# A change to a kernel

A Trainium2 kernel in raw Bass. Each change is traced through the code before it is run; then its result is given, and at the end why.

## The inputs

From the reference program:

~~~python
kernel_name = 'mk_flamingo_gated_d2_seqx_r8_5a30d8'
~~~

The reference program's inputs, by name, type and shape:

~~~text
x: float32 [4, 256, 256]
ctx_2048: float32 [4, 256, 256]
g_xattn: float32 [2]
g_ffn: float32 [2]
L0_xattn_Wq: float32 [256, 256]
L0_xattn_bq: float32 [256]
L0_xattn_Wkv: float32 [256, 512]
L0_xattn_bkv: float32 [512]
L0_xattn_Wp: float32 [256, 256]
L0_xattn_bp: float32 [256]
L0_ffn_router_weight: float32 [32, 256]
L0_ffn_e_bias: float32 [32]
L0_ffn_Wg: float32 [32, 176, 256]
L0_ffn_Wu: float32 [32, 176, 256]
L0_ffn_Wd: float32 [32, 256, 176]
L0_ffn_sWg: float32 [352, 256]
L0_ffn_sWu: float32 [352, 256]
L0_ffn_sWd: float32 [256, 352]
L1_ffn_gate_w: float32 [256, 32]
L1_ffn_wg: float32 [32, 256, 96]
L1_ffn_wu: float32 [32, 256, 96]
L1_ffn_wd: float32 [32, 96, 256]
L1_ffn_sg: float32 [256, 192]
L1_ffn_su: float32 [256, 192]
L1_ffn_sd: float32 [192, 256]
~~~

## The kernel

This version passes the check below. Parts that the changes do not touch are left out, as marked.

~~~python
from contextlib import ExitStack
import concourse.bass as bass
from concourse import mybir
F32 = mybir.dt.float32
F16 = mybir.dt.float16
BF16 = mybir.dt.bfloat16
I32 = mybir.dt.int32
U32 = mybir.dt.uint32
ALU = mybir.AluOpType
ACT = mybir.ActivationFunctionType
AX = mybir.AxisListType
P = 128
T = 1024
NT = T // P
# ... lines 15 to 41 left out
TOP = (8, 6)
BLOCKS = tuple((T * k + EXPERTS * (P - 1)) // P for k in TOP)
# ... lines 44 to 55 left out
def build(nc, a):
    ctx = ExitStack()
    with ctx:
# ... lines 59 to 91 left out
        stats = sb("stats", [P, NT, 6])
        mv = sb("mv", [P, NT, 2])
        rstd = sb("rstd", [P, NT])
# ... lines 95 to 138 left out
        before = sb("before", [P, P])
# ... lines 140 to 143 left out
        y_dram = [nc.dram_tensor(f"y_dram{i}", (T * TOP[i] + Y_RING * P, D), F32, kind="Internal").ap() for i in range(2)]
# ... lines 145 to 199 left out
        def norm_stats(dve, step, t, done, n=2):
            for i in range(t, t + n):
                last = dve.bn_stats(stats[:, i, :], x[:, i, :])
            step(last)
            for i in range(t, t + n):
                last = dve.bn_aggr(mv[:, i, :], stats[:, i, :])
            last.then_inc(done, 1)
        def norm_rstd(pool, step, t, turn, stats_ready, done, spread=1.0, n=2):
            at = slice(t, t + n)
            pool.wait_ge(stats_ready, turn + 1)
            pool.tensor_scalar(shift[:, at], mv[:, at, 0], -1.0, None, ALU.mult)
            step(pool.tensor_scalar(rstd[:, at], mv[:, at, 1], spread, spread * EPS, ALU.mult, ALU.add))
            step(pool.tensor_tensor(rstd[:, at], rstd[:, at], half[:, at], ALU.pow))
            pool.tensor_tensor(shift[:, at], shift[:, at], rstd[:, at], ALU.mult).then_inc(done, 1)
        def norm_apply(act, t, turn, rstd_ready, done, n=2):
            act.wait_ge(rstd_ready, turn + 1)
            for i in range(t, t + n):
                act.activation(xn[:, i, :], x[:, i, :], ACT.Identity, bias=shift[:, i:i + 1],
                               scale=rstd[:, i:i + 1]).then_inc(done, 1)
        c1 = {n: sem("c1_" + n) for n in (
            "dve", "pool", "ident", "stats", "rstd", "xn", "k_ps", "k_sb", "v_ps", "v_sb", "x_ps", "x_sb", "q_ps", "q_sb",
# ... lines 221 to 245 left out
        with nc.Block() as block:
# ... lines 247 to 267 left out
            def _(pool):
# ... lines 269 to 277 left out
                for u in range(NT // 2):
                    norm_rstd(pool, step, 2 * u, u, c1["stats"], c1["rstd"])
# ... lines 280 to 298 left out
                for layer in range(2):
                    k = TOP[layer]
# ... lines 301 to 306 left out
            def _(act):
# ... lines 308 to 315 left out
                norm_apply(act, 0, 0, c1["rstd"], c1["xn"])
                norm_apply(act, 2, 1, c1["rstd"], c1["xn"])
                act.wait_ge(ld["b"], 80)
                v_out(0)
                norm_apply(act, 4, 2, c1["rstd"], c1["xn"])
# ... lines 321 to 323 left out
                norm_apply(act, 6, 3, c1["rstd"], c1["xn"])
# ... lines 325 to 348 left out
            def _(dve):
                step = Chain(dve, c1["dve"])
                dve.wait_ge(ld["x"], 16)
                for u in range(NT // 2):
                    norm_stats(dve, step, 2 * u, c1["stats"])
# ... lines 354 to 492 left out
        SHARED = (3, 2)
        SUMMED_ON_PE = (1, 4, 7)
        GATE_SCALE = (2.5, 1.0)
        STEPS = HEADS0 * NT
# ... lines 497 to 501 left out
        for layer in range(2):
            for t in range(NT):
                units += [(layer, "shared", t, part) for part in range(SHARED[layer])]
            units += [(layer, "routed", b, 0) for b in range(BLOCKS[layer])]
        FIRST = (0, NT * SHARED[0] + BLOCKS[0])
        LAST = (FIRST[1], len(units))
        def routed(q):
            return units[q][1] == "routed"
# ... lines 510 to 512 left out
        def unit_of_block(n):
            layer = n >= BLOCKS[0]
            return FIRST[layer] + NT * SHARED[layer] + n - layer * BLOCKS[0]
        def ends(q):
            layer, kind, _, part = units[q]
            return kind == "routed" or part == SHARED[layer] - 1
# ... lines 519 to 526 left out
        def y_read(i):
            q = items[i]
            if routed(q):
                return cf["y_sb"], sum(1 for j in items[:i + 1] if routed(j))
            return cf["x_sh"], sum(1 for j in items[:i + 1] if not routed(j))
# ... lines 532 to 544 left out
        def scatters(layer, u):
            return [(k, t) for k in range(TOP[layer]) for t in (2 * u, 2 * u + 1)]
        c2 = {n: sem("c2_" + n) for n in ("max", "scores", "exp", "p16", "out_ps", "rden", "osb", "q_ps", "q")}
        pT_in = [sem(f"c2_pT_in{i}") for i in range(PT_RING)]
        cn = [{n: sem(f"cn{i}_" + n) for n in ("stats", "rstd", "xn")} for i in range(3)]
# ... lines 550 to 560 left out
        cf = {n: sem("cf_" + n) for n in (
            "xT_ps", "xT_sb", "g_ps", "s", "h", "hT_ps", "hT_sb", "down", "y_ps", "y_sb", "x_sh", "idx", "half", "pe_sum", "sum")}
        cx = {n: sem("cx_" + n) for n in (
            "scores", "bias", "exp", "rs", "pT_ps", "pT_a", "pT_d", "out_ps", "inv", "out", "x")}
# ... lines 565 to 577 left out
        with nc.Block() as block:
            @block.sync
            def _(sp):
                def turn(s):
                    sp.wait_ge(c2["p16"], s + 1)
                    if s >= PT_RING:
                        sp.wait_ge(c2["out_ps"], s - PT_RING + 1)
# ... lines 585 to 615 left out
                def blocks_in(layer):
                    sp.wait_ge(cp["tab"], layer + 1)
                    table = table_of(layer, 0)
                    sp.wait_ge(scattered[layer], 16 * NT * TOP[layer])
# ... lines 620 to 623 left out
                def sums_in(layer, t):
                    k = TOP[layer]
# ... lines 626 to 633 left out
                for s in range(STEPS):
                    turn(s)
                    if s in SHARED_AT:
                        sp.wait_ge(c2["q_ps"], SHARED_AFTER)
                        part = SHARED_AT.index(s)
                        sp.dma_start(sw[:, part, :], wffn[0][part]).then_inc(cw["shared"], 16)
                    if s in W_AT:
                        sp.wait_ge(c2["scores"], STEPS // 2)
                        tiles_in(0, 16 + W_AT.index(s), 1, gu0[0])
                sp.wait_ge(c2["scores"], STEPS)
                for first in (0, 4, 8, 12, 24, 28, 32, 36, 40):
                    if first == 32:
                        sp.wait_ge(c2["out_ps"], STEPS)
# ... lines 647 to 672 left out
            def _(pe):
                def scores(s):
                    t, head = step_at(s)
                    if t and head % 8 == 0:
                        pe.wait_ge(c2["q"], 2 * t - 1 + head // 8)
                    if s >= S_RING:
                        pe.wait_ge(c2["exp"], s - S_RING + 1)
# ... lines 680 to 682 left out
                    last.then_inc(c2["scores"], 1)
                def attend(s):
                    t, head = step_at(s)
                    if head == 0 and t >= 1:
                        pe.wait_ge(c2["osb"], t)
# ... lines 688 to 693 left out
                    last.then_inc(c2["out_ps"], 1)
                def q_transposed(j):
                    pe.wait_ge(c2["q"], j)
                    if j >= 10:
                        pe.wait_ge(cp["ranked"], j // 2 - 4)
                    q_tile_turned(pe, bank16(1, BF16), 1 + j // 2, j % 2 * 8, 8).then_inc(c2["q_ps"], 1)
                def o_transposed(u):
                    pe.wait_ge(c2["osb"], 2 * u + 2)
                    if u < 3:
                        pe.wait_ge(c2["q"], 10 + 2 * u)
                    if u == NT // 2 - 1:
                        pe.wait_ge(c2["exp"], STEPS)
                    elif u > 0:
                        pe.wait_ge(cp["ranked"], u)
                    ps = bank(post_bank(0, u))
                    for k in range(KD):
                        for i in range(2):
                            last = pe.transpose(ps[:, k * D + i * P:k * D + (i + 1) * P],
                                                osb[:, (2 * u + i) % TH, k * P:(k + 1) * P], ident[:, :])
                    last.then_inc(cp["o_ps"], 1)
# ... lines 714 to 721 left out
                def x_transposed(layer, u):
                    pe.wait_ge(cn[2 * layer]["xn"], 2 * u + 2)
# ... lines 724 to 756 left out
                def x_block_transposed(q):
                    layer, _, b, _ = units[q]
                    n = block_no(q)
                    slot = b % XS_RING
                    pe.wait_ge(xs_in[slot], 16 * ring_turn(layer, b, XS_RING))
                    if b == 0:
                        pe.wait_ge(cp["tab"], layer + 1)
                    if n >= 2:
                        pe.wait_ge(cf["xT_sb"], n - 1)
                    ps = bank((7, 0)[n % 2])
                    for k in range(KD):
                        last = pe.transpose(ps[:, k * P:(k + 1) * P], xs[:, slot, k * P:(k + 1) * P], ident[:, :])
                    last.then_inc(cf["xT_ps"], 1)
                def expert_in(q):
                    layer, _, b, _ = units[q]
                    if b == 0:
                        pe.wait_ge(cp["tab"], layer + 1)
                    _, of_block[q] = nc.values_load_multi_w_load_instructions(
                        tab[0:1, 1, b:b + 1], engines=(mybir.EngineType.PE,), min_val=0, max_val=EXPERTS - 1)
                def gate_up(q):
# ... lines 777 to 783 left out
                        pe.wait_ge(cp["x_sb"], turn_no(layer, index // 2))
                        for k in range(KD):
                            last = pe.matmul(out, xT[:, k, tile_cols(index)], sw[:, part, k * D:(k + 1) * D],
                                             start=k == 0, stop=k == KD - 1)
                    else:
                        n = block_no(q)
                        if index == 0 and layer == 0:
                            pe.wait_ge(gu0[0], 16 * (len(W_AT) + 5))
                            pe.wait_ge(gu0[1], 16 * 4)
                        elif index == 0:
                            pe.wait_ge(cw["gu1"], 16 * 6)
                            pe.wait_ge(cw["down1"], 16 * ROWS)
                        pe.wait_ge(cf["xT_sb"], n + 1)
                        for k in range(KD):
                            last = pe.matmul(out, xTs[:, n % 2, k, :],
                                             Wv[layer][:, k, :, :, bass.DynSlice(of_block[q][0], 1), :],
                                             start=k == 0, stop=k == KD - 1)
                    last.then_inc(cf["g_ps"], 1)
                def h_transposed(q):
                    pe.wait_ge(cf["h"], q + 1)
                    if q > 0:
                        pe.wait_ge(cf["hT_sb"], q)
                    _, rows, parts = unit_shape(q)
                    for c in range(parts):
                        last = pe.transpose(bank(4)[0:rows, c * P:(c + 1) * P], h[:, q % 2, c * rows:(c + 1) * rows], ident[:, :])
                    last.then_inc(cf["hT_ps"], 1)
                def down(q):
                    layer, kind, index, part = units[q]
                    i = item(q)
                    pe.wait_ge(cf["hT_sb"], q + 1)
                    if i >= 2 and part == 0:
                        pe.wait_ge(*y_read(i - 2))
                    _, rows, parts = unit_shape(q)
                    out = bank(5 + i % 2)[:, 0:D]
                    if kind == "routed" and layer == 0:
                        pe.wait_ge(dn_in[index % XS_RING], 32 * (index // XS_RING + 1))
                    for c in range(parts):
                        if kind == "shared":
                            w = sw[:, part, 2 * D:]
                        elif layer == 0:
                            w = dn[index % XS_RING][:, c, :]
                        else:
                            w = dn1[:, bass.DynSlice(of_block[q][0], 1), :].rearrange("p e n -> p (e n)")
                        last = pe.matmul(out, hT[0:rows, q % 2, c * P:(c + 1) * P], w, start=part == 0 and c == 0,
                                         stop=ends(q) and c == parts - 1)
                    last.then_inc(cf["down"], 1)
# ... lines 830 to 845 stand in the diff
                    pe.wait_ge(cn[1]["xn"], t + 1)
                    if n >= 2:
                        pe.wait_ge(cx["exp"], n - 1)
                    for m in range(2):
                        for u in range(2):
                            at = (n % 2 * 2 + u) * HD1
                            rows = slice(at, at + HD1)
                            last = pe.matmul(bank(2 + 2 * (n % 2) + u)[:, m * D:(m + 1) * D], xn[rows, t, m * P:(m + 1) * P],
                                             ctok[rows, t, :], start=True, stop=True)
                    last.then_inc(cx["scores"], 1)
                def turn1(n, u):
                    if u == 0:
                        pe.wait_ge(cx["exp"], n + 1)
                        pe.wait_ge(cx["pT_d"], n)
                    else:
                        pe.wait_ge(cx["pT_a"], n)
                    for k in range(2):
                        for m in range(2):
                            last = pe.transpose(bank(6 + u)[:, k * D + m * P:k * D + (m + 1) * P],
                                                a1p[:, n % A1_RING, u, m, k * P:(k + 1) * P], ident[:, :])
                    last.then_inc(cx["pT_ps"], 1)
                def attend1(t):
                    pe.wait_ge(cx["pT_a"], 2 * t + 2)
                    pe.wait_ge(cx["pT_d"], 2 * t + 2)
                    if t >= 1:
                        pe.wait_ge(cx["out"], t)
                    for k in range(2):
                        for j in range(PER_TILE):
                            at = slice(j * HD1, (j + 1) * HD1)
                            last = pe.matmul(bank(0)[at, 0:D],
                                             ctxT[:, k, t * P + j * HD1:t * P + (j + 1) * HD1],
                                             a1pT[t % 2][:, j, k, :], start=k == 0, stop=k == 1, skip_group_check=True)
                    pe.wait_ge(cx["rs"], 2 * t + 2)
                    for m in range(2):
                        for j in range(PER_TILE):
                            at = j % 2 * 2 + m
                            inverse = a1rs[:, (2 * t + j // 2) % A1_RING, at:at + 1]
                            last = pe.matmul(bank(0)[j * HD1:(j + 1) * HD1, D + m * P:D + (m + 1) * P],
                                             inverse.to_broadcast([P, HD1]), ident[:, :], start=True, stop=True,
                                             skip_group_check=True)
                    last.then_inc(cx["out_ps"], 1)
                of_block = {}
                for s in range(S_RING):
                    scores(s)
                for s in range(STEPS + LAG):
                    if s + S_RING < STEPS:
                        scores(s + S_RING)
                    w, at = divmod(s, 2 * HEADS0)
                    if 1 <= w <= 3:
                        if at == 5:
                            o_transposed(w - 1)
                        elif at == 7:
                            project(w - 1)
                        elif at == 11:
                            x_transposed(0, w - 1)
                        elif at == 13:
                            route(0, w - 1)
                        elif at == 23:
                            rank(0, w - 1)
                    if s in TURN_AT:
# ... lines 906 to 922 stand in the diff
                    u, at = divmod(i - 8, 4)
                    if i < 2 * NT:
                        scores1(i)
                    if 2 <= i < 2 * NT + 2:
                        turn1(i - 2, 0)
                        turn1(i - 2, 1)
                    if 4 <= i < 2 * NT + 4 and i % 2 == 0:
                        attend1((i - 4) // 2)
                    if at == 0 and 0 <= u < NT // 2:
                        x_transposed(1, u)
                    elif at == 1 and 0 <= u < NT // 2:
                        route(1, u)
                    elif at == 2 and 0 <= u < NT // 2:
                        rank(1, u)
                for i in range(LAST[1] - FIRST[1] + 2):
                    if i == 4:
                        spread(1)
                    ffn(1, i)
                for n, t in enumerate(SUMMED_ON_PE):
                    pe.wait_ge(*y2_landed(1, t))
                    for k in range(TOP[1]):
                        last = pe.matmul(bank(2 + n)[:, 0:D], ident[:, :], rows_of(1, t)[:, k * D:(k + 1) * D], start=k == 0,
                                         stop=k == TOP[1] - 1)
                    last.then_inc(cf["pe_sum"], 1)
            @block.scalar
            def _(act):
                def exp(s):
                    t, head = step_at(s)
                    act.wait_ge(c2["max"], s + 1)
                    if s >= 2:
                        act.wait_ge(c2["p16"], s - 1)
                    act.activation(e[:, s % 2, :], bank(s_bank(s), 2), ACT.Exp, bias=nmax[:, s % S_RING:s % S_RING + 1],
                                   accum_out=esum[:, t, head:head + 1]).then_inc(c2["exp"], 1)
                def o_out(u):
                    act.wait_ge(cp["o_ps"], u + 1)
                    for k in range(KD):
                        last = act.activation(oT[:, k, pair_cols(u)], bank(post_bank(0, u))[:, k * D:(k + 1) * D],
                                              ACT.Copy, scale=out_scale[:, k:k + 1])
                    last.then_inc(cp["o_sb"], 1)
                def x_out(layer, u):
                    act.wait_ge(cp["x_ps"], turn_no(layer, u))
                    act.activation(xT[:, :, pair_cols(u)], bank(post_bank(layer, u)).rearrange("p (k n) -> p k n", k=KD),
                                   ACT.Copy).then_inc(cp["x_sb"], 1)
                def route_out(layer, u):
                    act.wait_ge(cp["route_ps"], turn_no(layer, u))
                    act.wait_ge(cp["placed"], turn_no(layer, u) - 1)
                    act.activation(score[:, :, :], bank(post_bank(layer, u))[:, 0:2 * EXPERTS].rearrange("p (t e) -> p t e", t=2),
                                   ACT.Tanh, scale=0.5).then_inc(cp["route_sb"], 1)
                def x_block_out(q):
                    n = block_no(q)
                    act.wait_ge(cf["xT_ps"], n + 1)
                    if n >= 2:
                        act.wait_ge(cf["g_ps"], unit_of_block(n - 2) + 1)
                    act.activation(xTs[:, n % 2, :, :], bank((7, 0)[n % 2])[:, 0:D].rearrange("p (k n) -> p k n", k=KD),
                                   ACT.Copy).then_inc(cf["xT_sb"], 1)
                def silu(q):
                    act.wait_ge(cf["g_ps"], q + 1)
                    if q >= 2:
                        act.wait_ge(cf["h"], q - 1)
                    n_units, _, _ = unit_shape(q)
                    act.activation(sg[:, q % 2, 0:n_units], bank(2 + q % 2)[:, 0:n_units], ACT.Silu).then_inc(cf["s"], 1)
                def y_block_out(q):
                    layer, _, b, _ = units[q]
                    act.wait_ge(cf["down"], q + 1)
                    act.wait_ge(cf["idx"], block_no(q) + 1)
                    earlier = ring_turn(layer, b, Y_RING) - 1
                    if earlier:
                        act.wait_ge(y_out[b % Y_RING], 16 * earlier)
                    act.activation(ybuf[:, b % Y_RING, :], bank(5 + item(q) % 2)[:, 0:D], ACT.Copy,
                                   scale=dot[:, b % XS_RING, 1:2]).then_inc(cf["y_sb"], 1)
# ... lines 993 to 1002 stand in the diff
                    act.wait_ge(cx["bias"], n + 1)
                    if n >= A1_RING:
                        act.wait_ge(cx["pT_ps"], 2 * (n - A1_RING) + 2)
                        act.wait_ge(cx["rs"], n - A1_RING + 1)
                    for u in range(2):
                        for m in range(2):
                            at = 2 * u + m
                            last = act.activation(a1p[:, n % A1_RING, u, m, :], bank(2 + 2 * (n % 2) + u)[:, m * D:(m + 1) * D],
                                                  ACT.Exp, bias=a1nb[:, n % A1_RING, at:at + 1],
                                                  accum_out=a1sum[:, n % A1_RING, at:at + 1])
                    last.then_inc(cx["exp"], 1)
                def inverse_out1(t):
                    act.wait_ge(cx["out_ps"], t + 1)
                    act.activation(inv1[:, :], bank(0)[:, D:2 * D], ACT.Copy, scale=tgate[:, 1:2]).then_inc(cx["inv"], 1)
                def turned1(n):
                    t = n // 2
                    act.wait_ge(cx["pT_ps"], 2 * n + 2)
                    if t >= 2:
                        act.wait_ge(cx["out_ps"], t - 1)
                    act.activation(a1pT[t % 2][:, n % 2 * 2 + 1, :, :], bank(7).rearrange("p (k m) -> p k m", k=2),
                                   ACT.Copy).then_inc(cx["pT_a"], 1)
                for s in range(STEPS):
                    exp(s)
                    w, at = divmod(s, 2 * HEADS0)
                    if 1 <= w <= 3:
                        if at == 7:
                            o_out(w - 1)
                        elif at == 11:
                            norm_apply(act, 2 * w - 2, w - 1, cn[0]["rstd"], cn[0]["xn"])
                        elif at == 13:
# ... lines 1033 to 1045 stand in the diff
                norm_apply(act, 1, 1, cn[1]["rstd"], cn[1]["xn"], 1)
                for i in range(2 * NT + 6):
                    u, at = divmod(i - 8, 4)
                    if at == 0 and 0 <= u < NT // 2:
                        norm_apply(act, 2 * u, u, cn[2]["rstd"], cn[2]["xn"])
                    elif at == 1 and 0 <= u < NT // 2:
                        x_out(1, u)
                    if i < 2 * NT and i % 4 == 3 and i // 4 < 3:
                        norm_apply(act, 2 * (i // 4) + 2, i // 4 + 2, cn[1]["rstd"], cn[1]["xn"])
                    if 5 <= i < 2 * NT + 5 and i % 2 == 1:
                        inverse_out1((i - 5) // 2)
                    if i < 2 * NT:
                        exp1(i)
                    if at == 1 and 0 <= u < NT // 2:
                        route_out(1, u)
                    if 2 <= i < 2 * NT + 2:
                        turned1(i - 2)
                for i in range(LAST[1] - FIRST[1] + 2):
                    ffn(1, i)
            @block.vector
            def _(dve):
                step = Chain(dve, chain["dve"])
                def row_max(s):
                    dve.wait_ge(c2["scores"], s + 1)
                    if s >= S_RING:
                        dve.wait_ge(c2["exp"], s - S_RING + 1)
                    dve.tensor_reduce(nmax[:, s % S_RING:s % S_RING + 1], bank(s_bank(s), 2), AX.X,
                                      ALU.max, negate=True).then_inc(c2["max"], 1)
                def inverse_sum(t):
                    dve.wait_ge(c2["exp"], (t + 1) * HEADS0)
                    dve.reciprocal(rden[:, t, :], esum[:, t, :]).then_inc(c2["rden"], 1)
                def heads(v):
                    return v.rearrange("p (h d) -> p h d", h=HEADS0)
                def tile_out(t):
                    dve.wait_ge(c2["out_ps"], (t + 1) * HEADS0)
                    dve.wait_ge(c2["rden"], t + 1)
                    dve.tensor_tensor(heads(osb[:, t % TH, :]), heads(bank(0)[:, 0:D]),
                                      rden[:, t, :].unsqueeze(2).to_broadcast([P, HEADS0, HD0]), ALU.mult).then_inc(c2["osb"], 1)
                def post_x(u):
                    two = slice(2 * u, 2 * u + 2)
                    dve.wait_ge(cp["y_ps"], u + 1)
                    dve.scalar_tensor_tensor(x[:, two, :], bank(post_bank(0, u)).rearrange("p (t n) -> p t n", t=2), tgate[:, 0:1],
                                             x[:, two, :], ALU.mult, ALU.add).then_inc(cp["x"], 1)
                    dve.wait_ge(cp["x"], u + 1)
                    norm_stats(dve, step, 2 * u, cn[0]["stats"])
                def over_tokens(v, n):
                    return v.unsqueeze(1).to_broadcast([P, n, EXPERTS])
# ... lines 1093 to 1100 left out
                def choose0(part, u):
# ... lines 1102 to 1108 left out
                    elif part == 1:
# ... lines 1110 to 1114 left out
                    elif part == 2:
                        step(dve.tensor_reduce(gpad[:, :, 0:GROUPS], pairs[:, :, :, :], AX.X, ALU.max))
                        pick_first(gpad, top8, 2)
                    elif part == 3:
                        pick_marked(gpad, top8, gout, 2)
                        step(dve.tensor_tensor(gmask[:, :, :], gout[:, :, 0:GROUPS], gpad[:, :, 0:GROUPS], ALU.not_equal))
                    elif part == 4:
# ... lines 1122 to 1126 left out
                    elif part == 5:
# ... lines 1128 to 1138 left out
                def place(part, layer, u):
                    k = TOP[layer]
# ... lines 1141 to 1151 left out
                    elif part == 1:
# ... lines 1153 to 1158 left out
                    elif part == 2:
# ... lines 1160 to 1209 left out
                def hidden(q):
# ... lines 1211 to 1217 left out
                    if routed(q):
# ... lines 1219 to 1229 left out
                def goes_to(layer, b, part):
# ... lines 1231 to 1236 left out
                    elif part == 1:
# ... lines 1238 to 1256 left out
                def ffn(layer, i):
                    first, end = FIRST[layer], LAST[layer]
                    q = first + i
                    if first <= q - 1 < end:
                        hidden_turned(q - 1)
                    if q < end:
                        hidden(q)
                    if first <= q - 2 < end and not routed(q - 2) and ends(q - 2):
                        shared_out(q - 2)
                    if q < end and routed(q):
                        b = units[q][2]
                        if b == 0:
                            for part in range(3):
                                goes_to(layer, 0, part)
                        if b % IDX and b - b % IDX + IDX < BLOCKS[layer]:
                            goes_to(layer, b - b % IDX + IDX, b % IDX - 1)
                def pooled(layer, t):
                    return t >= 2 if layer == 0 else t in SUMMED_ON_PE
                def routed_sum(layer, t):
                    n = TOP[layer] // 2 * D
# ... lines 1277 to 1290 left out
                    elif not pooled(layer, t):
# ... lines 1292 to 1294 left out
                def sums_normed(t, n):
                    dve.wait_ge(cf["sum"], t + n)
                    norm_stats(dve, step, t, cn[1]["stats"], n)
                def row_max1(n):
                    dve.wait_ge(cx["scores"], n + 1)
                    if n >= A1_RING:
                        dve.wait_ge(cx["exp"], n - A1_RING + 1)
                    dve.tensor_reduce(a1nb[:, n % A1_RING, :], bank(2 + 2 * (n % 2), 2).rearrange("p (m n) -> p m n", n=D), AX.X,
                                      ALU.max, negate=True).then_inc(cx["bias"], 1)
                def inverse_sum1(n):
                    dve.wait_ge(cx["exp"], n + 1)
                    if n >= A1_RING:
                        dve.wait_ge(cx["out_ps"], (n - A1_RING) // 2 + 1)
                    dve.reciprocal(a1rs[:, n % A1_RING, :], a1sum[:, n % A1_RING, :]).then_inc(cx["rs"], 1)
                def turned1(n):
                    t = n // 2
                    dve.wait_ge(cx["pT_ps"], 2 * n + 1)
                    if t >= 2:
                        dve.wait_ge(cx["out_ps"], t - 1)
                    dve.tensor_copy(a1pT[t % 2][:, n % 2 * 2, :, :], bank(6).rearrange("p (k m) -> p k m", k=2)).then_inc(cx["pT_d"], 1)
                def tile_out1(t):
                    dve.wait_ge(cx["inv"], t + 1)
                    dve.tensor_tensor(out1[:, :], bank(0)[:, 0:D], inv1[:, :], ALU.mult).then_inc(cx["out"], 1)
                    dve.wait_ge(cx["out"], t + 1)
                    dve.tensor_tensor(x[:, t, :], x[:, t, :], out1[:, :], ALU.add).then_inc(cx["x"], 1)
                    if t % 2 == 1:
                        dve.wait_ge(cx["x"], t + 1)
                        norm_stats(dve, step, t - 1, cn[2]["stats"])
                def q_out(j):
                    dve.wait_ge(c2["q_ps"], j + 1)
                    dve.tensor_copy(q_turned(1 + j // 2, j % 2 * 8, 8),
                                    bank16(1, BF16).rearrange("p (h n) -> p h n", h=8)).then_inc(c2["q"], 1)
                for s in range(STEPS):
                    row_max(s)
                    if s - 3 in TURN_AT:
                        q_out(TURN_AT.index(s - 3))
                    t, at = divmod(s, HEADS0)
                    if t and at == 2:
                        inverse_sum(t - 1)
                    elif t and at == 6:
                        tile_out(t - 1)
                    w, at = divmod(s, 2 * HEADS0)
                    if 1 <= w <= 3:
                        if at == 11:
                            post_x(w - 1)
                        elif 17 <= at < 23:
                            choose0(at - 17, w - 1)
                        elif 23 <= at < 25:
                            place(at - 23, 0, w - 1)
# ... lines 1344 to 1364 stand in the diff
                    routed_sum(0, t)
                    sums_normed(t, 1)
                for i in range(2 * NT + 8):
                    u, at = divmod(i - 10, 4)
                    if at == 0 and 0 <= u < NT // 2:
                        choose1(u)
                    elif at == 1 and 0 <= u < NT // 2:
                        place(2, 1, u)
                        place(3, 1, u)
                    if i < 2 * NT:
                        row_max1(i)
                    if 1 <= i <= 2 * NT:
                        inverse_sum1(i - 1)
                    if 5 <= i < 2 * NT + 5 and i % 2 == 1:
                        tile_out1((i - 5) // 2)
                    if 2 <= i < 2 * NT + 2:
                        turned1(i - 2)
                    if i < 12 and i % 4 < 2:
                        routed_sum(0, i // 4 * 2 + 2 + i % 4)
                        if i % 4 == 1:
                            sums_normed(i // 4 * 2 + 2, 2)
                    if at == 0 and 0 <= u < NT // 2:
                        place(0, 1, u)
                        place(1, 1, u)
                for i in range(LAST[1] - FIRST[1] + 2):
                    if i == 1:
                        tables(0, 1)
                    elif i == 5:
                        tables(1, 1)
                    ffn(1, i)
                for t in range(NT):
                    routed_sum(1, t)
            @block.gpsimd
            def _(pool):
                step = Chain(pool, chain["pool"])
                def quantize(s):
                    pool.wait_ge(c2["exp"], s + 1)
                    if s >= P_RING:
                        pool.wait_ge(*pT_landed(s - P_RING))
                    pool.tensor_scalar(p16[:, s % P_RING, :], e[:, s % 2, :], PMAX, LIFT, ALU.mult,
                                       ALU.add).then_inc(c2["p16"], 1)
                def scatter(layer, i):
                    per = 2 * TOP[layer]
                    u = i // per
                    k, t = scatters(layer, u)[i % per]
                    if i == 0:
                        pool.wait_ge(padded[layer], 16)
                    if i % per == 0:
                        pool.wait_ge(cp["placed"], turn_no(layer, u))
                        pool.wait_ge(cn[2 * layer]["xn"], 2 * u + 2)
                    pool.indirect_dma_start(
                        xs_dram[layer][:, :], bass.IndirectOffsetOnAxis(posi[:, t, k:k + 1], 0), xaug[:, t, :],
                        None).then_inc(scattered[layer], 16)
                def y_scatter(layer, b):
                    n = layer * BLOCKS[0] + b
                    pool.wait_ge(cf["y_sb"], n + 1)
                    pool.wait_ge(cf["idx"], n + 1)
                    slot = b % XS_RING
                    pool.indirect_dma_start(
                        y_dram[layer][:, :], bass.IndirectOffsetOnAxis(idxi[:, slot:slot + 1], 0), ybuf[:, b % Y_RING, :],
                        None).then_inc(y_out[b % Y_RING], 16)
                def half_sum(layer, t):
                    n = TOP[layer] // 2 * D
                    y = rows_of(layer, t)
                    pool.wait_ge(*y2_landed(layer, t))
                    step(pool.tensor_tensor(y[:, 0:n], y[:, 0:n], y[:, n:2 * n], ALU.add))
                    n //= 2
                    pool.tensor_tensor(y[:, 0:n], y[:, 0:n], y[:, n:2 * n], ALU.add).then_inc(cf["half"], 1)
                sent = 0
                for s in range(STEPS):
                    quantize(s)
                    w, at = divmod(s, 2 * HEADS0)
                    if 1 <= w <= 3 and at == 9:
                        norm_rstd(pool, step, 2 * w - 2, w - 1, cn[0]["stats"], cn[0]["rstd"])
# ... lines 1439 to 1451 stand in the diff
                    norm_rstd(pool, step, t, turn, cn[1]["stats"], cn[1]["rstd"], 1.0 / SCALE1 ** 2, n)
                def rstd2(u):
                    norm_rstd(pool, step, 2 * u, u, cn[2]["stats"], cn[2]["rstd"])
                rstd1(0, 1, 0)
                rstd1(1, 1, 1)
                for t in range(2, 5):
                    half_sum(0, t)
                rstd1(2, 2, 2)
                for t in range(5, NT):
                    half_sum(0, t)
                rstd1(4, 2, 3)
                rstd2(0)
# ... lines 1464 to 1469 stand in the diff
                    elif i == 17:
                        rstd2(3)
                for b in range(BLOCKS[1]):
                    y_scatter(1, b)
def _columns(w):
    import numpy as np
    n = w.shape[1] // P
    return np.ascontiguousarray(w.reshape(KD, P, n, P).transpose(2, 1, 0, 3))
def _expert_tiles(gate, up, down, s_gate, s_up, s_down):
    import numpy as np
    e_, d, i = gate.shape
    j = i // ROWS
    def cols(w):
        return w.reshape(e_, d, j, ROWS).transpose(1, 2, 0, 3).reshape(d, j * P)
    rows = down.reshape(e_, j, ROWS, d).transpose(1, 0, 2, 3).reshape(j * P, d)
    pad = -s_gate.shape[1] % P
    g = np.concatenate([s_gate, np.zeros((d, pad), gate.dtype), cols(gate)], 1)
    u = np.concatenate([s_up, np.zeros((d, pad), gate.dtype), cols(up)], 1)
    r = np.concatenate([s_down, np.zeros((pad, d), gate.dtype), rows], 0)
    n = g.shape[1] // P
    g, u = _columns(g), _columns(u)
    gu = np.stack([g, u], 3).reshape(n, P, 4 * P)
    return np.ascontiguousarray(np.concatenate([gu, r.reshape(n, P, d)], 2))
def _arrays(inp):
    import numpy as np
    i = {k: np.asarray(v) for k, v in inp.items()}
    x = i["x"].reshape(T, D)
    c = i["ctx_2048"].reshape(T, D)
    return {
        "x": np.ascontiguousarray(x), "ctx": np.ascontiguousarray(c), "ctxT": np.ascontiguousarray(c.T),
        "g_xattn": i["g_xattn"], "g_ffn": i["g_ffn"],
        "Wq": i["L0_xattn_Wq"], "bq": i["L0_xattn_bq"], "Wkv": i["L0_xattn_Wkv"], "bk": i["L0_xattn_bkv"][:D],
        "bv": np.ascontiguousarray(i["L0_xattn_bkv"][D:].reshape(KD, P).T),
        "Wp": i["L0_xattn_Wp"], "bp": i["L0_xattn_bp"], "e_bias": i["L0_ffn_e_bias"],
        "rw": np.ascontiguousarray(np.stack([i["L0_ffn_router_weight"].T, i["L1_ffn_gate_w"]])),
        "wffn0": _expert_tiles(i["L0_ffn_Wg"].transpose(0, 2, 1), i["L0_ffn_Wu"].transpose(0, 2, 1),
                               i["L0_ffn_Wd"].transpose(0, 2, 1), i["L0_ffn_sWg"].T, i["L0_ffn_sWu"].T,
                               i["L0_ffn_sWd"].T),
        "wffn1": _expert_tiles(i["L1_ffn_wg"], i["L1_ffn_wu"], i["L1_ffn_wd"], i["L1_ffn_sg"], i["L1_ffn_su"],
                               i["L1_ffn_sd"]),
    }
def kernel(**inputs):
    import numpy as np
    import concourse.bacc as bacc
    from concourse.bass_utils import run_bass_kernel_spmd
    nc = bacc.Bacc("TRN2", target_bir_lowering=False, num_devices=1)
# ... lines 1516 to 1522 left out
~~~

## The check

Each version is built for the chip and then run in the instruction-level simulator with its race detector on. The run must end, and the outputs must be finite and agree with the reference within bounds. A version can fail by a data race, a semaphore race, a deadlock, NaN or inf, wrong values, a read of memory that it has not written, or a refusal by the build. The simulator fills memory that was never written with NaN and refuses most reads of bytes that still belong to an earlier tile. The race detector takes semaphore waits and drains, with what follows from them, as order. Queue order serves between TensorE's matmuls and transposes, except in the row-tile case below; on another engine it does not order a compute instruction's write after an earlier compute instruction's read, whatever the distance. It also counts as data races, when nothing orders them, two engines on one PSUM bank and 32-partition quadrant, reads included; two matmuls from different row tiles of one tiling mode into one bank and quadrant; and two Pool instructions in which different Q7 cores both read or both write the same 16 partitions, the cores being counted from each operand's start partition. A wait on an engine's compute instruction covers its earlier compute instructions. Most reads of SBUF or PSUM bytes last written under another tensor's name are refused, padding included.

## Change 1, to the kernel above

~~~diff
--- before.py
+++ after.py
@@ -830,16 +830,19 @@
                 def ffn(layer, i):
                     first, end = FIRST[layer], LAST[layer]
                     q = first + i
-                    if q + 1 < end and routed(q + 1):
+                    if q + 1 < end and routed(q + 1) and routed(q):
                         x_block_transposed(q + 1)
                     if q < end:
                         gate_up(q)
-                    if q + 1 < end and routed(q + 1):
+                    if q + 1 < end and routed(q + 1) and routed(q):
                         expert_in(q + 1)
                     if first <= q - 1 < end:
                         h_transposed(q - 1)
                     if first <= q - 2 < end:
                         down(q - 2)
+                    if q + 1 < end and routed(q + 1) and not routed(q):
+                        x_block_transposed(q + 1)
+                        expert_in(q + 1)
                 def scores1(n):
                     t = n // 2
                     pe.wait_ge(ld["ctok"], 16)
@@ -906,17 +909,22 @@
                         q_transposed(TURN_AT.index(s))
                     if s >= LAG:
                         attend(s - LAG)
-                o_transposed(3)
-                for i in range(LAST[0] - FIRST[0] + 2):
-                    if i == 1:
+                    if s == STEPS:
+                        pe.wait_ge(c2["exp"], STEPS)
+                    if s in (STEPS, STEPS + 1):
+                        ffn(0, s - STEPS)
+                for i in range(2, LAST[0] - FIRST[0] + 2):
+                    if i == 3:
+                        o_transposed(3)
+                    elif i == 4:
                         project(3)
-                    elif i == 4:
+                    elif i == 7:
                         x_transposed(0, 3)
-                    elif i == 5:
+                    elif i == 8:
                         route(0, 3)
-                    elif i == 6:
+                    elif i == 9:
                         rank(0, 3)
-                    elif i == 9:
+                    elif i == 12:
                         spread(0)
                     ffn(0, i)
                 for i in range(2 * NT + 7):
@@ -993,10 +1001,12 @@
                 def ffn(layer, i):
                     first, end = FIRST[layer], LAST[layer]
                     q = first + i
-                    if q + 1 < end and routed(q + 1):
+                    if q + 1 < end and routed(q + 1) and routed(q):
                         x_block_out(q + 1)
                     if q < end:
                         silu(q)
+                    if q + 1 < end and routed(q + 1) and not routed(q):
+                        x_block_out(q + 1)
                     if first <= q - 2 < end and routed(q - 2):
                         y_block_out(q - 2)
                 def exp1(n):
@@ -1033,13 +1043,14 @@
                             x_out(0, w - 1)
                         elif at == 15:
                             route_out(0, w - 1)
-                o_out(3)
                 for i in range(LAST[0] - FIRST[0] + 2):
                     if i == 3:
+                        o_out(3)
+                    elif i == 6:
                         norm_apply(act, 6, 3, cn[0]["rstd"], cn[0]["xn"])
-                    elif i == 4:
+                    elif i == 7:
                         x_out(0, 3)
-                    elif i == 5:
+                    elif i == 8:
                         route_out(0, 3)
                     ffn(0, i)
                 norm_apply(act, 0, 0, cn[1]["rstd"], cn[1]["xn"], 1)
@@ -1344,21 +1355,22 @@
                         elif 27 <= at < 29:
                             place(at - 25, 0, w - 1)
                 inverse_sum(NT - 1)
-                tile_out(NT - 1)
                 for i in range(LAST[0] - FIRST[0] + 2):
-                    if i == 1:
+                    if i == 2:
+                        tile_out(NT - 1)
+                    elif i == 4:
                         post_x(3)
-                    elif i == 5:
+                    elif i == 8:
                         for part in range(6):
                             choose0(part, 3)
                         place(0, 0, 3)
                         place(1, 0, 3)
-                    elif i == 6:
+                    elif i == 9:
                         place(2, 0, 3)
                         place(3, 0, 3)
-                    elif i == 7:
+                    elif i == 10:
                         tables(0, 0)
-                    elif i == 10:
+                    elif i == 13:
                         tables(1, 0)
                     ffn(0, i)
                 for t in range(2):
@@ -1439,13 +1451,14 @@
                     if s >= 61 and s % 2 == 1:
                         scatter(0, sent)
                         sent += 1
-                while sent < 42:
-                    scatter(0, sent)
-                    sent += 1
-                norm_rstd(pool, step, 6, 3, cn[0]["stats"], cn[0]["rstd"])
-                while sent < NT * TOP[0]:
-                    scatter(0, sent)
-                    sent += 1
+                for j in range(sent, NT * TOP[0]):
+                    if j == 40:
+                        norm_rstd(pool, step, 6, 3, cn[0]["stats"], cn[0]["rstd"])
+                    if j < 48:
+                        pool.wait_ge(cf["s"], j - sent + 1)
+                    elif j < 56:
+                        pool.wait_ge(cf["s"], j - 48 + 16)
+                    scatter(0, j)
                 for b in range(BLOCKS[0]):
                     y_scatter(0, b)
                 def rstd1(t, n, turn):
@@ -1464,6 +1477,8 @@
                 rstd1(6, 2, 4)
                 rstd2(1)
                 for i in range(NT * TOP[1]):
+                    if 30 <= i < 46:
+                        pool.wait_ge(cf["s"], FIRST[1] + i - 29)
                     scatter(1, i)
                     if i == 10:
                         rstd2(2)
~~~

### Trace

1. The hunks, in order.
- PE `ffn`: at the shared-to-routed boundary, `x_block_transposed(q + 1)` and `expert_in(q + 1)` move behind `down(q - 2)`. Touches bank 7 or 0, `cf["xT_ps"]`.
- PE main: `ffn(0, 0)` and `ffn(0, 1)` move into the attend loop at `s = STEPS, STEPS + 1`, behind a wait on `c2["exp"]`; `o_transposed(3)` through `spread(0)` shift to i = 3, 4, 7, 8, 9, 12. Touches banks 2, 3, 4 and `post_bank(0, 3)`.
- ACT `ffn`: boundary `x_block_out` moves after `silu(q)`.
- ACT main: `o_out(3)` at i = 3; `norm_apply`, `x_out`, `route_out` at 6, 7, 8.
- DVE main: `tile_out(7)` at i = 2, `post_x(3)` at 4, routing at 8 to 13.
- Pool layer 0: scatters paced by `cf["s"]`; `norm_rstd(…, 6, 3, …)` at j = 40.
- Pool layer 1: scatters 30 to 45 wait on `cf["s"]`.

2. Numbers. NT = 8; FIRST[0] = 0; layer 0 has 24 shared units (q = 0 to 23), q = 24 is block 0; layer 1 has 16 shared units. STEPS = 8·HEADS0. `TURN_AT` handling `head // 8` with two halves per tile gives HEADS0 = 16, STEPS = 128. Check against the removed code: scatters at odd s from 61 to 127 give sent = 34, consistent with the old `while sent < 42`. LAG must be at least 2 for `ffn(0, 1)` to be emitted; its value is left out.

3. Can the early `ffn(0, 0)`, `ffn(0, 1)` collide with the score banks? `gate_up(q)` writes `bank(2 + q % 2)` (the bank `silu` reads). The new `pe.wait_ge(c2["exp"], STEPS)` precedes both. `exp(s)` waits on `c2["max"]` ≥ s + 1, so all ACT and DVE reads of score banks are done, and bank 4 for `h_transposed(0)` is free too. `attend` writes bank 0 only. Closed by that wait.

4. Do the remaining attends depend on work behind the early units? `attend(s - LAG)` needs pT from SP `turn`, which needs `c2["p16"]` from pool `quantize`, all before the pool's new waits. `h_transposed(0)` in `ffn(0, 1)` needs `cf["h"]` ≥ 1: DVE runs `row_max(127)`, `inverse_sum(7)` (exp 128), then `hidden(0)`, which needs ACT `silu(0)`, issued straight after `exp(127)`. None needs `out_ps` = 128. DVE `ffn(0, 1)`: `hidden_turned(0)` and `hidden(1)` need PE `ffn(0, 1)`, satisfied. `tile_out(7)` at i = 2 waits on `out_ps` 128, which PE reaches before its `ffn(0, 2)`. The shared weights `sw` load at `SHARED_AT` steps inside SP's turn loop; the PE wait on them is left out. No cycle.

5. The chain for pair 3, trip by trip.
- PE i=3 `o_transposed(3)` waits `osb` ≥ 8 (DVE i=2) and exp 128. ACT i=3 `o_out(3)` before `silu(3)`: met.
- PE i=4 `project(3)` needs `o_sb`; DVE i=4 `post_x(3)` waits `y_ps` 4, then increments `cn[0]["stats"]` to 4. DVE reaches i=4 after `hidden(3)`, which needs `silu(3)`.
- Pool `norm_rstd` at j = 40, then ACT i=6 `norm_apply`, PE i=7 `x_transposed`, ACT i=7 `x_out`, PE/ACT i=8 route, DVE i=8 `place(0/1)`, PE i=9 `rank`, DVE i=9 `place(2/3)`, `tables` at 10 and 13, `spread` at 12. From `x_transposed` onward every offset is the old one plus 3, so each producer still stands at an equal or earlier trip than its consumer.

6. Does the pool's pacing close a cycle with `norm_apply` at ACT i = 6? For j = 34 to 39 the waits are `cf["s"]` ≥ 1 to 6. At j = 40 `norm_rstd` is issued before the wait for 7. ACT at i = 6 has issued `silu(0)` to `silu(5)`, so `cf["s"]` can reach 6 exactly. `silu(5)` needs `g_ps` 6 from PE `ffn(0, 5)` and `cf["h"]` ≥ 4; PE before it needs `h_transposed(3)`, `down(2)`, `project(3)`, none behind the pool. So 6 is reached, rstd follows, ACT continues. With the norm one j later this would hang; as written it closes with no margin, provided sent = 34, which step 2 supports.

7. Remaining layer-0 pool waits. j = 41 to 47 wait for 8 to 14; j = 48 to 55 for 16 to 23, plus `placed` and `xn` ≥ 8 at j = 48 (DVE i ≤ 9, ACT i = 6). All are silus of shared units q ≤ 22. Shared units read `xT` tile `q // 3`, tiles 6, 7 from q = 18, after `x_out(0, 3)` at i = 7, waited by `cp["x_sb"]`. The first PE instruction needing `scattered[0]` = 16·64, through SP's wait in `blocks_in(0)`, is `x_block_transposed(24)`, now at the end of PE `ffn(0, 23)`. `silu(22)` precedes it. No cycle.

8. Boundary reorder. PE `ffn(23)`: `gate_up(23)`, `h_transposed(22)`, `down(21)`, then the block transpose. ACT `ffn(23)`: `silu(23)`, then `x_block_out(24)`. PE `ffn(24)`: `x_block_transposed(25)`, `gate_up(24)` waits `xT_sb` ≥ 1. `of_block[24]` is set before use in `gate_up(24)`. Order of `xT_ps` and `xT_sb` increments is unchanged. For layer 1 the bank (7 or 0) is written later than before, behind `pe.wait_ge(cp["tab"], layer + 1)`, unchanged.

9. Layer-1 pool waits. i = 30 to 45 wait for FIRST[1] + 1 to FIRST[1] + 16, that is silus of all 16 shared units. Is `silu(FIRST[1] + 15)` behind the scatters? In the old order ACT ran `x_block_out` first and would have hung; after the change both PE `gate_up` and ACT `silu` of that unit precede the block transpose. Is `rstd2(3)` behind them? It is at i = 17 < 30. `placed` for u = 3 at i = 36 comes from DVE's attention loop, before its ffn. Closed by the two `not routed(q)` hunks.

10. PSUM use of `post_bank(0, 3)` among ffn banks. Its value is left out. `o_transposed(3)` formerly preceded all ffn work and now sits at i = 3, among writes to banks 2 to 6; `project(3)`, `x_transposed`, `route` already interleaved with ffn trips, so their bank is distinct from those in rotation or guarded. Earlier readers of that bank: for u = 3 the code waits only on exp 128 and `osb` 8. The `osb` increment now comes later in DVE order, and a wait on an engine's compute instruction covers its earlier compute instructions, so `place` reads for pair 2 and `tile_out(7)` are covered as before. ACT's earlier reads precede `exp(127)`.

11. Bank 0 and `x`. `tile_out(7)` reads bank 0 at DVE i = 2; next PE writers come after `osb` 8. `shared_out` updates `x` for tile 0 at i = 4 and tiles 6, 7 from i = 22, after `post_x(3)` and after `norm_apply` at ACT i = 6, covered through later silus and `hidden`.

12. Weighing. No printed line yields a race or cycle. The riskiest new items are the `cf["s"]` ≥ 6 wait before `norm_rstd` at j = 40 and the early `gate_up(0)`, closed by `pe.wait_ge(c2["exp"], STEPS)`. Residual doubt lies in unprinted buffer aliasing (`sg`, `h`, `hT` against attention buffers still live during the last attends) and `post_bank`. The version is forecast to pass.

Verdict before the run: it passes the check (chance of passing: 66 in 100).

### Result

The version passed the check. It also gave the right result on a Trainium2 chip.

## Why change 1 passed

A near version deadlocked:

~~~text
DeadlockException: Deadlock detected!
simulate(): machine quiescent with 15 timeline(s) still parked — deadlock:
  Core 0: PL waits for ACT, ACT waits for PL.
  Core 0: PL is stuck at I-23416 (RegisterMove, just before kernel.py:1422): cf_s (Sem217) is 6 and must be >= 7. ACT I-17523 (Activation, kernel.py:988) would add 1, but comes 3 instructions after I-17519, where ACT is stuck; 207 more instructions would add to it.
  Core 0: ACT is stuck at I-17519 (Activation, kernel.py:217): cn0_rstd (Sem154) is 3 and must be >= 4. PL I-23428 (TensorTensor, kernel.py:213) would add 1, but comes 7 instructions after I-23416, where PL is stuck.
[cut]
~~~

From that version to this one:

~~~diff
--- before.py
+++ after.py
@@ -831,9 +831,9 @@
                     first, end = FIRST[layer], LAST[layer]
                     q = first + i
-                    if q + 1 < end and routed(q + 1):
+                    if q + 1 < end and routed(q + 1) and routed(q):
                         x_block_transposed(q + 1)
                     if q < end:
                         gate_up(q)
-                    if q + 1 < end and routed(q + 1):
+                    if q + 1 < end and routed(q + 1) and routed(q):
                         expert_in(q + 1)
                     if first <= q - 1 < end:
@@ -841,4 +841,7 @@
                     if first <= q - 2 < end:
                         down(q - 2)
+                    if q + 1 < end and routed(q + 1) and not routed(q):
+                        x_block_transposed(q + 1)
+                        expert_in(q + 1)
                 def scores1(n):
                     t = n // 2
@@ -999,8 +1002,10 @@
                     first, end = FIRST[layer], LAST[layer]
                     q = first + i
-                    if q + 1 < end and routed(q + 1):
+                    if q + 1 < end and routed(q + 1) and routed(q):
                         x_block_out(q + 1)
                     if q < end:
                         silu(q)
+                    if q + 1 < end and routed(q + 1) and not routed(q):
+                        x_block_out(q + 1)
                     if first <= q - 2 < end and routed(q - 2):
                         y_block_out(q - 2)
@@ -1448,5 +1453,5 @@
                         sent += 1
                 for j in range(sent, NT * TOP[0]):
-                    if j == 42:
+                    if j == 40:
                         norm_rstd(pool, step, 6, 3, cn[0]["stats"], cn[0]["rstd"])
                     if j < 48:
~~~

The tightest place is the Pool loop over `range(sent, NT * TOP[0])`. The rule comes from the code: an engine stops at a `wait_ge` until the count arrives, so Pool may not wait for a `cf["s"]` increment that ACT issues only after it has itself waited on Pool work that stands behind that wait. ACT issues `silu(0)` to `silu(5)`, then at `i == 6` calls `norm_apply(act, 6, 3, ...)`, which waits for `cn[0]["rstd"]` ≥ 4. Until then `cf["s"]` stops at 6. Odd s from 61 to 127 gives sent = 34, so `j - sent + 1` is 6 at j = 39 and 7 at j = 40. `if j == 40:` issues `norm_rstd` ahead of the wait for 7, with no margin.

The near version has `if j == 42:`, so the wait for 7 comes first. Its message matches: PL holds at cf_s 6 needing 7, ACT holds at cn0_rstd 3 needing 4, and PL's I-23428 that would add 1 lies behind PL's stuck point. The PE and ACT `ffn` hunks in that diff act only at the shared-to-routed boundary (i = 23 in layer 0), so they have no part in this hang at i = 6; they concern the layer-1 waits of step 9, which this message does not report. In the original kernel no `cf["s"]` wait stood before this `norm_rstd`. The version with 41 was not run; by the same count it would hang.

The trace in hindsight. The forecast was right. Step 6 decided it: `cf["s"]` caps at 6 before `norm_apply`, and the near version's message shows exactly 6 against 7 and 3 against 4. Step 2's HEADS0 = 16 and STEPS = 128 were inferred, as the definition of HEADS0 is left out; the message's values fit sent = 34. Steps 4 and 10 rested on left-out lines (LAG, the wait on `sw`, `post_bank`), and step 10 leaned on earlier interleaving rather than a printed guard. The pass settles those doubts and the aliasing doubt of step 12 for the checker; the separate chip run also gave the right result.

To carry over. When one engine's loop gains pacing waits on another engine's counter, count how far that counter can rise before the other engine blocks on work from the first, and check that this work is issued before the first wait beyond that value.
